# A change to a kernel

A Trainium2 kernel in raw Bass. Each change is traced through the code before it is run; then its result is given, and at the end why.

## The inputs

From the reference program:

~~~python
kernel_name = 'mk_seq_postln_d1_jaxref_r8_33ce8c'
_drawn_inputs = setup_inputs
def setup_inputs(seed: int=0):
    np.random.seed(seed)
    _w = jnp.asarray
    def _L0_attn_setup():
        import math
        import jax, jax.numpy as jnp
        import numpy as np
        B, C, D = (4, 256, 128)
        DQ = DV = 64
        H = 16
        key = jax.random.key(seed)
        kx, kq, kk, kv, kw = jax.random.split(key, 5)
        x = jax.random.normal(kx, (B, C, D), dtype=jnp.float32)
        Q = jax.random.normal(kq, (DQ, D, H), dtype=jnp.float32) / math.sqrt(D)
        K = jax.random.normal(kk, (DQ, D, H), dtype=jnp.float32) / math.sqrt(D)
        V = jax.random.normal(kv, (DV, D, H), dtype=jnp.float32) / math.sqrt(D)
        W = jax.random.normal(kw, (D, DV, H), dtype=jnp.float32) / math.sqrt(DV)
        return {'x': x, 'Q': Q, 'K': K, 'V': V, 'W': W}
    _L0_attn_in = _L0_attn_setup()
    def _L0_ffn_setup():
        import jax, jax.numpy as jnp
        import numpy as np
        TOP_K = 2
        key = jax.random.key(seed)
        k1, k2, k3, k4 = jax.random.split(key, 4)
        B, T, D, F, E = (2, 128, 128, 256, 8)
        x = jax.random.normal(k1, (B, T, D), dtype=jnp.float32)
        Wg = jax.random.normal(k2, (D, E), dtype=jnp.float32) * 0.02
        W1 = jax.random.normal(k3, (E, D, F), dtype=jnp.float32) * 0.02
        W2 = jax.random.normal(k4, (E, F, D), dtype=jnp.float32) * 0.02
        return {'x': x, 'Wg': Wg, 'W1': W1, 'W2': W2}
    _L0_ffn_in = _L0_ffn_setup()
    _d = {'L0_attn_x': _L0_attn_in['x'], 'L0_attn_Q': _L0_attn_in['Q'], 'L0_attn_K': _L0_attn_in['K'], 'L0_attn_V': _L0_attn_in['V'], 'L0_attn_W': _L0_attn_in['W'], 'L0_ffn_Wg': _L0_ffn_in['Wg'], 'L0_ffn_W1': _L0_ffn_in['W1'], 'L0_ffn_W2': _L0_ffn_in['W2']}
    _x0 = _d['L0_attn_x']
    _d['L0_attn_x'] = jax.random.normal(jax.random.fold_in(jax.random.key(seed), 1), (4, 512, 128), dtype=_x0.dtype)
    del _x0
    return _d
def setup_inputs(seed=0):
    import zlib
    import numpy as np
    out = dict(_drawn_inputs(seed))
    spreads = {}
    factors = {'L0_attn_Q': 8.0, 'L0_attn_K': 8.0}
    for name, (base, spread) in spreads.items():
        noise = np.random.default_rng([zlib.crc32(name.encode()), seed]).standard_normal(out[name].shape)
        drawn = base * np.exp(spread * noise) if base else spread * noise
        out[name] = jnp.asarray(drawn.astype(out[name].dtype))
    for name, factor in factors.items():
        out[name] = (out[name] * factor).astype(out[name].dtype)
    return out
~~~

## The kernel

This version passes the check below. Parts that the changes do not touch are left out, as marked.

~~~python
from contextlib import ExitStack
import concourse.bass as bass
from concourse import mybir
F32 = mybir.dt.float32
F32R = mybir.dt.float32r
F16 = mybir.dt.float16
BF16 = mybir.dt.bfloat16
U32 = mybir.dt.uint32
ALU = mybir.AluOpType
ACT = mybir.ActivationFunctionType
P = 128
BANK = 512
EPS = 1e-5
MASKED = -1e30
def post_ln_layer(nc, x, Q, K, V, W, Wg, W1, W2, out):
    B, T, D = x.shape
    DQ, _, H = Q.shape
    DV = V.shape[0]
    E, _, F = W1.shape
    QT = T // P
    HP = H // 2
    FT = E * F // P
    FPE = F // P
    TOP = 2
    NBLK = QT * (QT + 1) // 2
    VW = DV + 2
    UNITS = 2 * QT
    ROTATE, PREP_X1T, PREP_GATE, PREP_ROWS, OUT_AT = 6, 6, 9, 13, 3
    LAG = 3
    RING = 4
    QK_SCALE = (DQ / D) / DQ
    Z_SCALE = 1.0 / H
    assert E == HP and D == P and T == BANK and DQ == DV == 64 and E == 8 and HP == UNITS
    def blk(i, j):
        return i * (i + 1) // 2 + j
    S_PIECE = [0, 0, 1, 2]
    S_AT = [0, 256, 0, 0]
    S_COLS = [256, 256, 384, 512]
    PIECES = 3
    PT_PIECES = [(0, 4), (4, NBLK)]
    a_dram = nc.dram_tensor("a_parts", (H, P, 2 * P), F32).ap()
    xt_dram = nc.dram_tensor("xt_parts", (B, P, 2, T), F32).ap()
    x_tiles = x.rearrange("b (t p) d -> b p t d", p=P)
    w2_tiles = W2.rearrange("e (c f) d -> e f c d", f=P)
    out_tiles = out.rearrange("b (t p) d -> b p t d", p=P)
    with ExitStack() as ctx:
        def sb(name, shape, dt, c=ctx):
            return c.enter_context(nc.sbuf_tensor(name, shape, dt))
        def sem(name):
            return ctx.enter_context(nc.semaphore(name))
        ps_s = ctx.enter_context(nc.psum_tensor("ps_s", [P, 2, BANK], F32))
        ps_t = ctx.enter_context(nc.psum_tensor("ps_t", [P, 3, BANK], F32))
        ps_g = ctx.enter_context(nc.psum_tensor("ps_g", [P, BANK], F32))
        ps_y = ctx.enter_context(nc.psum_tensor("ps_y", [P, BANK], F32))
        ps_z = ctx.enter_context(nc.psum_tensor("ps_z", [P, BANK], F32))
        ident = sb("ident", [P, P], F32)
        mask = sb("mask", [P, T], F32)
        iota8 = sb("iota8", [P, QT, E], F32)
        eps_in = sb("eps_in", [P, 2, QT], F32)
        wg = sb("wg", [P, E], F32)
        vt = sb("vt", [P, 2, H * DV], F32R)
        wc = sb("wc", [P, 2, HP * D], F32R)
        w1 = sb("w1", [P, 2, E * F], F32R)
        w2 = sb("w2", [P, 2, FT * D], F32R)
        w_raw = sb("w_raw", [P, 2, E * F], F32)
        w_raw1, w_raw2 = w_raw[:, 0, :], w_raw[:, 1, :]
        zeros = sb("zeros", [P, BANK], F32)
        zeros_b = zeros[:, :].bitcast(BF16)
        v1 = sb("v1", [P, 2, QT, H, VW], BF16)
        v2 = sb("v2", [P, 2, QT, H, DV], BF16)
        v3 = sb("v3", [P, 2, QT, H, DV], BF16)
        v_rest = sb("v_rest", [P, 2, BANK], F32)
        g_hi = sb("g_hi", [P, 2, T], F32R)
        g_lo = sb("g_lo", [P, 2, T], F32R)
        p = sb("p", [P, 2, NBLK * P], F32)
        neg_max = sb("neg_max", [P, 2, QT], F32)
        x1 = sb("x1", [P, B, QT, D], F32)
        sel_raw = sb("sel_raw", [2 * E, E * P], F32)
        a_st = sb("a_st", [P, 2, 2 * P], F32R)
        xt = sb("xt", [P, 2, 2, T], F32R)
        xt_in = sem("xt_in")
        xv_in = sem("xv_in")
        x_in = sem("x_in")
        wz_in = sem("wz_in")
        x1_in = sem("x1_in")
        out_stored = sem("out_stored")
        wait_carrier = sem("wait_carrier")
        g_filled, g_hi_done, g_lo_done = sem("g_filled"), sem("g_hi_done"), sem("g_lo_done")
        s_filled, max_done, exp_done = sem("s_filled"), sem("max_done"), sem("exp_done")
        pt_filled, pt_hi_done, pt_lo_done = sem("pt_filled"), sem("pt_hi_done"), sem("pt_lo_done")
        pv_filled, recip_done, y_done = sem("pv_filled"), sem("recip_done"), sem("y_done")
        v_filled, v1_done, v_full_done = sem("v_filled"), sem("v1_done"), sem("v_full_done")
        v_rest_done, v2_done, v3_done = sem("v_rest_done"), sem("v2_done"), sem("v3_done")
        first_v1, first_rest, first_dve, first_pool = (sem("first_v1"), sem("first_rest"), sem("first_dve"),
                                                       sem("first_pool"))
        yt_filled, yt_hi_done, yt_lo_done = sem("yt_filled"), sem("yt_hi_done"), sem("yt_lo_done")
        z_step, zt_done, zn_filled, zn_taken = sem("z_step"), sem("zt_done"), sem("zn_filled"), sem("zn_taken")
        ln1_step, ln1_rstd = sem("ln1_step"), sem("ln1_rstd")
        x1t_filled, x1t_done, x1t_hi_done, x1t_lo_done = (sem("x1t_filled"), sem("x1t_done"), sem("x1t_hi_done"),
                                                          sem("x1t_lo_done"))
        logit_filled, gate_step, gate_exp = sem("logit_filled"), sem("gate_step"), sem("gate_exp")
        ct_filled, ct_done = sem("ct_filled"), sem("ct_done")
        sel_step = sem("sel_step")
        c_filled, c_done = sem("c_filled"), sem("c_done")
        up_filled, hid_done, hid_hi_done, hid_lo_done = (sem("up_filled"), sem("hid_done"), sem("hid_hi_done"),
                                                         sem("hid_lo_done"))
        down_step, col2_done, on_filled = sem("down_step"), sem("col2_done"), sem("on_filled")
        ln2_step, ln2_rstd, on_taken = sem("ln2_step"), sem("ln2_rstd"), sem("on_taken")
        def three_passes(dst, w_parts, m_parts, start=True, stop=True):
            for k, (a, b) in enumerate(((0, 0), (0, 1), (1, 0))):
                last = nc.tensor.matmul(dst, w_parts[a], m_parts[b], start=start and k == 0, stop=stop and k == 2)
            return last
        def wait_apart(dve, semaphore, value):
            dve.wait_ge(semaphore, value)
            dve.sem_inc(wait_carrier, 1)
        def row_max(dve, n, k, q, guard=None):
            if q == 0 and guard is not None:
                wait_apart(dve, pt_filled, guard)
            if q != 1:
                wait_apart(dve, s_filled, PIECES * n + S_PIECE[q] + 1)
            w = (q + 1) * P
            nc.vector.tensor_tensor_reduce(
                p[:, k, blk(q, 0) * P:(blk(q, q) + 1) * P],
                ps_s[:, (k + S_PIECE[q]) % 2, S_AT[q]:S_AT[q] + w], mask[:, T - w:T], -1.0, 3e38, ALU.add,
                ALU.min, neg_max[:, k, q:q + 1]).then_inc(max_done, 1)
        def scores(pe, n, k, slot, piece, guard):
            if guard is not None:
                pe.wait_ge(max_done, guard)
            for q in range(QT):
                if S_PIECE[q] == piece:
                    ins = three_passes(ps_s[:, (k + piece) % 2, S_AT[q]:S_AT[q] + S_COLS[q]],
                                       [g[:, k, q * P:(q + 1) * P] for g in (g_hi, g_lo)],
                                       [xt[:, slot, c, 0:S_COLS[q]] for c in range(2)])
            ins.then_inc(s_filled, 1)
        a_all = w_raw[:, :, :].bitcast(F32R).rearrange("p q (h k c) -> p (q h) k c", k=2, c=P)
        xt_rest = x1[:, :, :, :].bitcast(F32R).rearrange("p (b k) t d -> p b k (t d)", k=2)
        in_q, in_k, in_v, in_w, in_w12, in_wg = [
            sem(f"loaded_{n}") for n in ("q", "k", "v", "w", "w12", "wg")]
        in_x = [sem(f"loaded_x{b}") for b in range(B)]
        const_step = sem("const_step")
        setup_filled = sem("setup_filled")
        setup_hi = sem("setup_hi")
        setup_lo = sem("setup_lo")
# ... lines 144 to 149 left out
        with ExitStack() as sctx:
# ... lines 151 to 159 left out
            def setup_bank(k):
                return [ps_t[:, 0, :], ps_t[:, 1, :], ps_t[:, 2, :], ps_g[:, :], ps_y[:, :],
                        ps_z[:, :]][k % BANKS]
            BANKS = 6
            jobs = [("x", 0), ("a", 0), ("v", 0), ("v", 1), ("u", 0), ("u", 1), ("g", 0), ("u", 2), ("u", 3),
# ... lines 165 to 174 left out
            def done_by(kind, n):
                return splits.index((kind, n)) + 1
# ... lines 177 to 186 left out
            def job_in(k, kind):
                bank = setup_bank(k)
                return bank.rearrange("p (h d) -> p h d", h=4) if kind == "a" else bank
            def first_unit(u):
                return (v_rest[:, u % 2, :].rearrange("p (h v) -> p h v", v=DV),
                        (slice(None), 0, u // 2, slice(u % 2 * 8, u % 2 * 8 + 8)))
            with nc.Block() as block:
                @block.sync
                def _(sp):
                    sp.dma_start(x_raw[:, 0:QT, :], x_tiles[0]).then_inc(in_x[0], 16)
                    sp.dma_start(k_raw[:, :], K.rearrange("q d h -> q (d h)")).then_inc(in_k, 16)
                    for b in range(1, B):
                        sp.dma_start(x_raw[:, b * QT:(b + 1) * QT, :], x_tiles[b]).then_inc(in_x[b], 16)
                    sp.wait_ge(setup_lo, done_by("a", 0))
                    for k in range(2):
                        sp.dma_start(a_st[:, k, :].bitcast(F32),
                                     a_all[:, k].bitcast(F32).rearrange("p k c -> p (k c)")).then_inc(a_in[k], 16)
                    for n in range(H // 4):
                        sp.wait_ge(setup_lo, done_by("a", n))
                        sp.dma_start(a_dram[4 * n:4 * n + 4].rearrange("h p c -> p h c"),
                                     a_all[:, 4 * n:4 * n + 4].bitcast(F32).rearrange("p h k c -> p h (k c)")
                                     ).then_inc(a_out, 16)
                @block.gpsimd
                def _(pool):
                    pool.memset(ident[:, :], 0.0).then_inc(const_step, 1)
                    pool.wait_ge(const_step, 1)
                    pool.affine_select(out=ident[:, :], in_=ident[:, :], compare_op=ALU.not_equal, fill=1.0, base=0,
                                       pattern=[[-1, P]], channel_multiplier=1).then_inc(const_step, 1)
                    pool.memset(mask[:, :], 0.0).then_inc(const_step, 1)
                    pool.memset(eps_in[:, 1, :], -0.5).then_inc(const_step, 1)
                    pool.iota(iota8[:, :, :], pattern=[[0, QT], [1, E]], base=0, channel_multiplier=0,
                              allow_small_or_imprecise_dtypes=True).then_inc(const_step, 1)
                    pool.wait_ge(const_step, 3)
                    pool.affine_select(out=mask[:, T - P:T], in_=mask[:, T - P:T], compare_op=ALU.is_ge, fill=MASKED,
                                       base=0, pattern=[[-1, P]], channel_multiplier=1).then_inc(const_step, 1)
                    pool.memset(zeros[:, :], 0.0).then_inc(const_step, 1)
                    pool.memset(v1[:, :, :, :, DV:VW], 1.0).then_inc(const_step, 1)
                    pool.wait_ge(const_step, 8)
                    pool.wait_ge(in_w, 16)
                    for i in range(2):
                        hs = slice(i * 8, i * 8 + 8)
                        pool.tensor_tensor(w_h[:, :].rearrange("d (h v) -> d h v", h=H)[:, hs],
                                           wo_raw[:, :].rearrange("d (v h) -> d h v", h=H)[:, hs],
                                           zeros[:, :].rearrange("p (h v) -> p h v", v=DV),
                                           ALU.add).then_inc(w_sorted, 1)
                    for s, u in enumerate(range(0, UNITS, 2)):
                        rest, at = first_unit(u)
                        pool.wait_ge(first_rest, u + 1)
                        pool.tensor_tensor(v2[at], rest, zeros[:, :].rearrange("p (h v) -> p h v", v=DV),
                                           ALU.add).then_inc(first_pool, 1)
                        pool.wait_ge(first_pool, 2 * s + 1)
                        pool.tensor_tensor(v3[at], rest, v2[at], ALU.subtract).then_inc(first_pool, 1)
                @block.scalar
                def _(act):
                    act.dma_start(q_raw[:, :], Q.rearrange("q d h -> q (d h)")).then_inc(in_q, 16)
                    act.dma_start(v_raw[:, :], V.rearrange("v d h -> v (d h)")).then_inc(in_v, 16)
                    act.dma_start(wo_raw[:, :], W.rearrange("d v h -> d (v h)")).then_inc(in_w, 16)
                    act.dma_start(wg[:, :], Wg).then_inc(in_wg, 16)
                    act.wait_ge(const_step, 8)
                    for k, (kind, n) in enumerate(filling):
                        act.wait_ge(setup_filled, k + 1)
                        if kind == "u":
                            at = first_unit(n)[1]
                            nc.scalar.activation(v1[(*at, slice(0, DV))],
                                                 setup_bank(k).rearrange("p (h v) -> p h v", v=DV),
                                                 ACT.Copy).then_inc(first_v1, 1)
                        else:
                            dst, scale = job_out(kind, n, 0)
                            nc.scalar.activation(dst, job_in(k, kind), ACT.Copy, scale=scale).then_inc(setup_hi, 1)
                @block.vector
                def _(dve):
                    k = 0
                    for kind, n in jobs:
                        if kind == "s":
                            dve.wait_ge(const_step, 6)
                            for q in ((0, 1, 2) if n == 0 else (3,)):
                                row_max(dve, 0, 0, q)
                            continue
                        if kind == "u":
                            rest, at = first_unit(n)
                            if n >= 2 and n % 2 == 0:
                                dve.wait_ge(first_pool, n)
                            dve.wait_ge(first_v1, n + 1)
                            nc.vector.tensor_tensor(rest, setup_bank(k).rearrange("p (h v) -> p h v", v=DV),
                                                    v1[(*at, slice(0, DV))], ALU.subtract).then_inc(first_rest, 1)
                            if n % 2 == 1:
                                dve.wait_ge(first_rest, n + 1)
                                nc.vector.tensor_copy(v2[at], rest).then_inc(first_dve, 1)
                                dve.wait_ge(first_dve, n)
                                nc.vector.tensor_tensor(v3[at], rest, v2[at], ALU.subtract).then_inc(first_dve, 1)
                                dve.wait_ge(first_dve, n + 1)
                        else:
                            dve.wait_ge(setup_hi, done_by(kind, n))
                            dst, scale = job_out(kind, n, 1)
                            nc.vector.scalar_tensor_tensor(out=dst, in0=job_in(k, kind), scalar=scale,
                                                           in1=job_out(kind, n, 0)[0], op0=ALU.mult,
                                                           op1=ALU.subtract).then_inc(setup_lo, 1)
                        k += 1
                @block.tensor
                def _(pe):
                    pe.wait_ge(const_step, 2)
                    k = 0
                    for kind, n in jobs:
                        if kind == "s":
                            pe.wait_ge(setup_lo, done_by("g", 0))
                            for piece in ((0, 1) if n == 0 else (2,)):
                                scores(pe, 0, 0, 0, piece, 2 if piece == 2 else None)
                            continue
                        if k >= BANKS:
                            taken(pe, k - BANKS)
                        bank = setup_bank(k)
                        k += 1
                        if kind == "u":
                            if n < 2:
                                pe.wait_ge(setup_lo, done_by("v", n))
                            t = n // 2
                            last = three_passes(bank, [xt[:, 0, q, t * P:(t + 1) * P] for q in range(2)],
                                                [vt[:, q, n % 2 * BANK:(n % 2 + 1) * BANK] for q in range(2)])
                        elif kind == "g":
                            pe.wait_ge(a_in[n], 16)
                            pe.wait_ge(setup_lo, done_by("x", 0))
                            last = three_passes(bank, [a_st[:, n, q * P:(q + 1) * P] for q in range(2)],
                                                [xt[:, 0, q, :] for q in range(2)])
                        elif kind == "x":
                            pe.wait_ge(in_x[n], 16)
                            for t in range(QT):
                                last = nc.tensor.transpose(bank[:, t * P:(t + 1) * P], x_raw[:, n * QT + t, :],
                                                           ident[:, :])
                        elif kind == "a":
                            if n == 0:
                                pe.wait_ge(in_q, 16)
                                pe.wait_ge(in_k, 16)
                            for h in range(4):
                                last = nc.tensor.matmul(bank[:, h * P:(h + 1) * P], q_h[:, 4 * n + h, :],
                                                        k_h[:, 4 * n + h, :], start=True, stop=True)
                        elif kind == "v":
                            if n == 0:
                                pe.wait_ge(in_v, 16)
                            for h in range(8):
                                last = nc.tensor.transpose(bank[:, h * DV:(h + 1) * DV], v_h[:, 8 * n + h, :],
                                                           ident[0:DV, 0:DV])
                        else:
                            pe.wait_ge(w_sorted, 2)
                            for c in range(4):
                                last = nc.tensor.transpose(bank[:, c * P:(c + 1) * P],
                                                           w_h[:, (4 * n + c) * P:(4 * n + c + 1) * P], ident[:, :])
                        last.then_inc(setup_filled, 1)
# ... lines 334 to 336 left out
        ct = sb("ct", [2 * E, T], F32R)
# ... lines 338 to 345 left out
        yt_lo = sb("yt_lo", [P, T], F32R)
        col = sb("col", [P, T], F32)
        res = sb("res", [P, QT, D], F32)
        st = sb("st", [P, QT, 6], F32)
# ... lines 350 to 369 left out
        LN_STEPS = 1 + QT + QT + 1 + QT
        Z_STEPS = HP + 1
        V_BASE = 1
        GATE_SPLIT = 1 + QT + QT + 1 + 1 + TOP
        GATE_STEPS = 1 + QT + QT + 1 + 1 + TOP + 3 + TOP + 3
# ... lines 375 to 388 left out
        def experts(eng, stage):
            for s in range(ROTATE):
                stage(0, s, False)
            with eng.Fori(0, B - 1) as b:
                for s in range(ROTATE, FT + ROTATE):
                    stage(b, s, False)
            for s in range(ROTATE, FT + OUT_AT):
                stage(B - 1, s, True)
        with nc.Block() as block:
            @block.sync
            def _(sp):
# ... lines 400 to 433 left out
                def pair(b, i, last, final):
# ... lines 435 to 444 left out
                    if last:
                        sp.wait_ge(zn_taken, b + 1)
                        sp.dma_start(x_nat[:, :, :], x_tiles[b]).then_inc(x_in, 16)
                    if not (final and last):
                        for k in range(2):
                            load_a(n + k + 2, k, (2 * i + k + 4) % H)
# ... lines 451 to 464 left out
                def stage_x1(b):
                    sp.dma_start(x1_fix, x1[:, b, :, :].rearrange("p t d -> p (t d)")).then_inc(x1_in, 16)
# ... lines 467 to 475 left out
                def stage(b, s, final):
                    if s == PREP_X1T and not final:
                        sp.wait_ge(x1t_filled, b + 2)
                        stage_x1((b + 2) % B)
                    if s == FT + OUT_AT - final:
                        sp.wait_ge(ln2_step, LN_STEPS * (b + 1) + 1)
                        sp.dma_start(out_tiles[b], x2[:, :, :]).then_inc(out_stored, 16)
# ... lines 483 to 489 left out
            def _(pool):
                pool.memset(sel_raw[:, :], 0.0).then_inc(sel_step, 1)
                for r in range(2):
                    pool.wait_ge(sel_step, r + 1)
                    pool.affine_select(out=sel_raw[:, :].rearrange("p (e c) -> p e c", e=E),
                                       in_=sel_raw[:, :].rearrange("p (e c) -> p e c", e=E),
                                       compare_op=ALU.not_equal, fill=1.0, base=-r * E,
                                       pattern=[[-1, E], [0, P]], channel_multiplier=1).then_inc(sel_step, 1)
                pool.sem_inc(v_rest_done, V_BASE)
                pool.sem_inc(v2_done, V_BASE)
                pool.sem_inc(v3_done, V_BASE)
                def split_v(s, slot, t, half):
                    hs = bass.ds(half * 8, 8)
                    rest = v_rest[:, 0, :].rearrange("p (h v) -> p h v", v=DV)
                    pool.wait_ge(v3_done, s)
                    pool.wait_ge(v_full_done, s + 1)
                    pool.tensor_tensor(rest, v_full[:, :].rearrange("p (h v) -> p h v", v=DV),
                                       v1[:, slot, t, hs, 0:DV], ALU.subtract).then_inc(v_rest_done, 1)
                    pool.wait_ge(v_rest_done, s + 1)
                    pool.tensor_tensor(v2[:, slot, t, hs, :], rest,
                                       zeros[:, :].rearrange("p (h v) -> p h v", v=DV), ALU.add).then_inc(v2_done, 1)
                    pool.wait_ge(v2_done, s + 1)
                    pool.tensor_tensor(v3[:, slot, t, hs, :], rest, v2[:, slot, t, hs, :],
                                       ALU.subtract).then_inc(v3_done, 1)
                def split_w(c):
                    at = bass.ds(c * F, F)
                    for q, (w, raw) in enumerate(((w1, w_raw1), (w2, w_raw2))):
                        pool.wait_ge(w_hi, 2 * c + q + 1)
                        pool.tensor_tensor(w[:, 1, at], raw[:, at], w[:, 0, at], ALU.subtract).then_inc(w_lo, 1)
                def pair(b, i, last, final):
                    if not final:
                        split_v(b * UNITS + i - 2 + V_BASE, (b + 1) % 2, (i - 2) % QT, (i - 2) // QT)
                    else:
                        split_w(i - 2)
                        if last:
                            split_w(i - 1)
                            split_w(i)
                def rstd_of(step_sem, rstd_sem, b):
                    pool.wait_ge(step_sem, LN_STEPS * b + 2 + 2 * QT + (1 if step_sem is ln2_step else 0))
                    pool.tensor_tensor(rstd[:, :], eps_in[:, 0, :], eps_in[:, 1, :], ALU.pow).then_inc(rstd_sem, 1)
                def first_pair(b):
                    split_v(b * UNITS + UNITS - 2 + V_BASE, (b + 1) % 2, QT - 2, 1)
                def second_pair(b):
                    rstd_of(ln1_step, ln1_rstd, b)
                    split_v(b * UNITS + UNITS - 1 + V_BASE, (b + 1) % 2, QT - 1, 1)
                attention(pool, lambda: None, pair, first_pair, second_pair, lambda: rstd_of(ln1_step, ln1_rstd, B - 1))
                def stage(b, s, final):
                    if s < FT or not final:
                        pool.wait_ge(hid_hi_done, FT * b + s + 1)
                        if not isinstance(b, int) or b > 0 or s >= RING:
                            pool.wait_ge(down_step, FT * b + s - RING + 1)
                        pool.tensor_tensor(hid_lo[s % RING], hid[s % RING], hid_hi[s % RING],
                                           ALU.subtract).then_inc(hid_lo_done, 1)
                    if s == FT + OUT_AT - final:
                        rstd_of(ln2_step, ln2_rstd, b)
                experts(pool, stage)
            @block.scalar
            def _(act):
                def v_high(m, s, slot, t, half, bank):
                    hs = bass.ds(half * 8, 8)
                    act.wait_ge(v_filled, m + 1)
                    nc.scalar.activation(v1[:, slot, t, hs, 0:DV], bank.rearrange("p (h v) -> p h v", v=DV),
                                         ACT.Copy).then_inc(v1_done, 1)
                    act.wait_ge(v1_done, m + 1)
                    act.wait_ge(v3_done, s)
                    nc.scalar.activation(v_full[:, :], bank, ACT.Copy).then_inc(v_full_done, 1)
                def g_high(n, k):
                    act.wait_ge(g_filled, n + 1)
                    nc.scalar.activation(g_hi[:, k, :], ps_g[:, :], ACT.Copy).then_inc(g_hi_done, 1)
                def yt_high(b, c, bank):
                    act.wait_ge(yt_filled, b * HP + c + 1)
                    act.wait_ge(z_step, Z_STEPS * b + c + 1)
                    nc.scalar.activation(yt_hi[:, :], bank, ACT.Copy).then_inc(yt_hi_done, 1)
                def start():
                    act.sem_inc(g_hi_done, 2)
                    act.sem_inc(v1_done, UNITS)
                    act.sem_inc(v_full_done, V_BASE)
                    for k in range(2):
                        step(k, k, k)
                    second(0)
                    act.wait_ge(sel_step, 3)
                    nc.scalar.activation(sel[:, :], sel_raw[:, :], ACT.Copy).then_inc(sel_step, 1)
                def split_w(c):
                    at = bass.ds(c * F, F)
                    act.wait_ge(in_w12, 32 * c + 48)
                    for w, raw in ((w1, w_raw1), (w2, w_raw2)):
                        nc.scalar.activation(w[:, 0, at], raw[:, at], ACT.Copy).then_inc(w_hi, 1)
                def pt_high(n, k, c):
                    lo, hi = PT_PIECES[c]
                    act.wait_ge(pt_filled, 2 * n + c + 1)
                    nc.scalar.activation(pt_hi[:, k, lo * P:hi * P],
                                         ps_t[:, :, :].rearrange("p k c -> p (k c)")[:, lo * P:hi * P],
                                         ACT.Copy).then_inc(pt_hi_done, 1)
                def step(n, k, static_n=None, unit=None, split=(), chunk=None, z_of=None, ahead=True):
                    for q in range(QT):
                        act.wait_ge(max_done, n * QT + q + 1)
                        at = slice(blk(q, 0) * P, (blk(q, q) + 1) * P)
                        nc.scalar.activation(p[:, k, at], p[:, k, at], ACT.Exp, bias=neg_max[:, k, q:q + 1],
                                             scale=-1.0).then_inc(exp_done, 1)
                    if z_of is not None:
                        act.wait_ge(z_step, Z_STEPS * (z_of + 1))
                        nc.scalar.activation(col[:, :], ps_z[:, :], ACT.Copy).then_inc(zt_done, 1)
                    if ahead:
                        act.wait_ge(s_filled, PIECES * (n + 1))
                        g_high(n + 2, k)
                    if static_n is None:
                        act.wait_ge(pv_filled, n - 1)
                    pt_high(n, k, 0)
                    if chunk is not None:
                        yt_high(*chunk, ps_g[:, :])
                    pt_high(n, k, 1)
                    if unit is not None:
                        b, j = unit
                        v_high(b * UNITS + j + UNITS, b * UNITS + j + V_BASE, (b + 1) % 2, j % QT, j // QT,
                               ps_g[:, :])
                    for e in split:
                        split_w(e)
                def pair(b, i, last, final):
                    n = b * H + 2 * i
                    ahead = not (last and final)
                    step(n, 0, unit=None if final else (b, i - 2), split=(i - 2,) if final else (), ahead=ahead)
                    step(n + 1, 1, chunk=(b, i - 1), split=(i - 1, i) if final and last else (), ahead=ahead)
                def first_pair(b):
                    n = (b + 1) * H
                    step(n, 0, unit=(b, UNITS - 2))
                    step(n + 1, 1, chunk=(b, HP - 1))
                def second(b, unit=None, z_of=None):
                    step(b * H + 2, 0, unit=unit, z_of=z_of)
                    step(b * H + 3, 1, chunk=(b, 0))
                def second_pair(b):
                    second(b + 1, (b, UNITS - 1), b)
                def take_x1t(b):
                    act.wait_ge(x1t_filled, b + 1)
                    nc.scalar.activation(x1t[:, :], ps_g[:, :], ACT.Copy).then_inc(x1t_done, 1)
                def gate_part(b):
                    act.wait_ge(gate_step, GATE_STEPS * b + 2 + 2 * QT)
                    nc.scalar.activation(gate[:, 1, :], gate[:, 0, :], ACT.Exp).then_inc(gate_exp, 1)
                def take_ct(b):
                    act.wait_ge(ct_filled, b + 1)
                    nc.scalar.activation(ct[:, :], ps_y[0:2 * E, :], ACT.Copy).then_inc(ct_done, 1)
                def end():
                    act.wait_ge(v3_done, (B - 1) * UNITS + V_BASE)
                    take_x1t(0)
                    yt_high(B - 1, HP - 1, row_bank)
                    act.wait_ge(z_step, Z_STEPS * B)
                    nc.scalar.activation(col[:, :], ps_z[:, :], ACT.Copy).then_inc(zt_done, 1)
                    gate_part(0)
                    take_ct(0)
                attention(act, start, pair, first_pair, second_pair, end)
                def take_row(b, e):
                    act.wait_ge(c_filled, E * b + e + 1)
                    if not isinstance(b, int) or b > 0 or e >= 2:
                        act.wait_ge(hid_done, FT * b + (e - 1) * FPE)
                    nc.scalar.activation(c_row[e % 2], row_bank, ACT.Copy).then_inc(c_done, 1)
                def stage(b, s, final):
                    if s < FT or not final:
                        if s == 0:
                            take_row(b, 0)
                        if s % FPE == 1 and (s + 1 < FT or not final):
                            take_row(b, (s + 1) // FPE)
                        act.wait_ge(hid_done, FT * b + s + 1)
                        if not isinstance(b, int) or b > 0 or s >= RING:
                            act.wait_ge(down_step, FT * b + s - RING + 1)
                        nc.scalar.activation(hid_hi[s % RING], hid[s % RING], ACT.Copy).then_inc(hid_hi_done, 1)
                    if not final and s == PREP_X1T:
                        take_x1t(b + 1)
                    if not final and s == PREP_GATE:
                        gate_part(b + 1)
                    if not final and s == PREP_ROWS:
                        take_ct(b + 1)
                    if s == FT + OUT_AT - 1:
                        act.wait_ge(down_step, FT * (b + 1))
                        nc.scalar.activation(col[:, :], ps_z[:, :], ACT.Copy).then_inc(col2_done, 1)
                experts(act, stage)
            @block.vector
            def _(dve):
                def g_low(n, k):
                    dve.wait_ge(g_hi_done, n + 1)
                    nc.vector.tensor_tensor(g_lo[:, k, :], ps_g[:, :], g_hi[:, k, :],
                                            ALU.subtract).then_inc(g_lo_done, 1)
                def norm(n, k):
                    ps = ps_y[:, 0:QT * VW].rearrange("p (t c) -> p t c", c=VW)
                    dve.wait_ge(pv_filled, n + 1)
                    nc.vector.reciprocal(r_sum[:, :], ps[:, :, DV]).then_inc(recip_done, 1)
                    dve.wait_ge(recip_done, n + 1)
                    nc.vector.tensor_tensor(y[:, :, k * DV:(k + 1) * DV], ps[:, :, 0:DV],
                                            r_sum[:, :].unsqueeze(2).to_broadcast([P, QT, DV]),
                                            ALU.mult).then_inc(y_done, 1)
                def pt_low(n, k, c):
                    lo, hi = PT_PIECES[c]
                    dve.wait_ge(pt_hi_done, 2 * n + c + 1)
                    nc.vector.tensor_tensor(pt_lo[:, k, lo * P:hi * P],
                                            ps_t[:, :, :].rearrange("p k c -> p (k c)")[:, lo * P:hi * P],
                                            pt_hi[:, k, lo * P:hi * P], ALU.subtract).then_inc(pt_lo_done, 1)
                def yt_low(m, bank):
                    dve.wait_ge(yt_hi_done, m + 1)
                    nc.vector.tensor_tensor(yt_lo[:, :], bank, yt_hi[:, :], ALU.subtract).then_inc(yt_lo_done, 1)
                dve.sem_inc(ln2_step, 1)
                dve.sem_inc(zn_taken, 1)
                dve.sem_inc(on_taken, 1)
                def start():
                    dve.sem_inc(g_lo_done, 2)
                    step(0, 0, free=True, norm_before=False)
                    step(1, 1)
                    step(2, 0)
                    step(3, 1, chunk=0)
                def step(n, k, free=False, chunk=None, z_of=None, more=True, ahead=True, norm_before=True):
                    if more:
                        for q in range(QT - 1):
                            row_max(dve, n + 1, 1 - k, q, None if free else 2 * n)
                    if ahead:
                        g_low(n + 2, k)
                    pt_low(n, k, 0)
                    if more:
                        row_max(dve, n + 1, 1 - k, QT - 1)
                    if chunk is not None:
                        yt_low(chunk, ps_g[:, :])
                    pt_low(n, k, 1)
                    if z_of is not None:
                        first_residual(z_of)
                    if norm_before:
                        norm(n - 1, 1 - k)
                def pair(b, i, last, final):
                    n = b * H + 2 * i
                    ahead = not (last and final)
                    step(n, 0, ahead=ahead)
                    step(n + 1, 1, chunk=b * HP + i - 1, more=ahead, ahead=ahead)
                def residual(b, step_sem, src, shortcut, filled):
                    dve.wait_ge(filled, b + 1)
                    nc.vector.tensor_tensor(res[:, :, :], src.rearrange("p (t d) -> p t d", d=D), shortcut,
                                            ALU.add).then_inc(step_sem, 1)
                def moments(c, step_sem, taken):
                    wait_apart(dve, step_sem, c + 1)
                    dve.sem_inc(taken, 1)
                    for t in range(QT):
                        nc.vector.bn_stats(st[:, t, :], res[:, t, :]).then_inc(step_sem, 1)
                    wait_apart(dve, step_sem, c + 1 + QT)
                    for t in range(QT):
                        nc.vector.bn_aggr(mv[:, t, :], st[:, t, :]).then_inc(step_sem, 1)
                    dve.wait_ge(step_sem, c + 1 + 2 * QT)
                    nc.vector.tensor_scalar(eps_in[:, 0, :], mv[:, :, 1], EPS, None, ALU.add).then_inc(step_sem, 1)
                def normalise(b, step_sem, rstd_sem, dst, guard):
                    dve.wait_ge(rstd_sem, b + 1)
                    if guard is not None:
                        dve.wait_ge(*guard)
                    for t in range(QT):
                        nc.vector.tensor_scalar(dst[:, t, :], res[:, t, :], mv[:, t, 0:1], rstd[:, t:t + 1],
                                                ALU.subtract, ALU.mult).then_inc(step_sem, 1)
                def first_residual(b):
                    dve.wait_ge(x_in, 16 * (b + 1))
                    residual(b, ln1_step, ps_g[:, :], x_nat[:, :, :], zn_filled)
                def first_norm(b):
                    dve.wait_ge(xt_out, 16)
                    normalise(b, ln1_step, ln1_rstd, x1[:, b, :, :], None)
                def first_pair(b):
                    n = (b + 1) * H
                    step(n, 0)
                    step(n + 1, 1, chunk=b * HP + HP - 1)
                def second_pair(b):
                    n = (b + 1) * H + 2
                    step(n, 0, z_of=b)
                    moments(LN_STEPS * b, ln1_step, zn_taken)
                    step(n + 1, 1, chunk=(b + 1) * HP)
                    first_norm(b)
                def split_x1t(b):
                    slot = b % 2
                    dve.wait_ge(x1t_done, b + 1)
                    nc.vector.tensor_copy(x1t_parts[:, slot, 0, :], x1t[:, :]).then_inc(x1t_hi_done, 1)
                    dve.wait_ge(x1t_hi_done, b + 1)
                    nc.vector.tensor_tensor(x1t_parts[:, slot, 1, :], x1t[:, :], x1t_parts[:, slot, 0, :],
                                            ALU.subtract).then_inc(x1t_lo_done, 1)
                def choose(b, part=None):
                    g = [GATE_STEPS * b + (GATE_SPLIT if part == 1 else 0)]
                    def sync():
                        dve.wait_ge(gate_step, g[0])
                    def did(ins):
                        ins.then_inc(gate_step, 1)
                        g[0] = g[0] + 1
                    if part != 1:
                        largest(b, g, did, sync)
                    if part != 0:
                        weigh(b, g, did, sync)
                def largest(b, g, did, sync):
                    dve.wait_ge(logit_filled, b + 1)
                    did(nc.vector.tensor_copy(logit[:, :, :],
                                              ps_y[:, 0:QT * E].rearrange("p (t e) -> p t e", e=E)))
                    wait_apart(dve, gate_step, g[0])
                    for t in range(QT):
# ... lines 778 to 817 left out
                def stage(b, s, final):
                    if s < FT or not final:
                        dve.wait_ge(up_filled, FT * b + s + 1)
                        if s % FPE == 0:
                            dve.wait_ge(c_done, E * b + s // FPE + 1)
                        if not isinstance(b, int) or b > 0 or s >= RING:
                            dve.wait_ge(hid_lo_done, FT * b + s - RING + 1)
                        nc.vector.scalar_tensor_tensor(out=hid[s % RING], in0=up_bank[s % RING], scalar=0.0,
                                                       in1=c_row[s // FPE % 2], op0=ALU.max,
                                                       op1=ALU.mult).then_inc(hid_done, 1)
                    if not final and s == PREP_X1T:
                        split_x1t(b + 1)
                    if not final and s in (PREP_GATE, PREP_GATE + 2):
                        choose(b + 1, (s - PREP_GATE) // 2)
                    if s == FT + OUT_AT - final:
                        residual(b, ln2_step, ps_g[:, :], x1[:, b, :, :], on_filled)
                        moments(LN_STEPS * b + 1, ln2_step, on_taken)
                    if s == FT + OUT_AT + 1 or (final and s == FT + OUT_AT - 1):
                        normalise(b, ln2_step, ln2_rstd, x2[:, :, :], (out_stored, (b + 1) * 16))
                experts(dve, stage)
            @block.tensor
            def _(pe):
# ... lines 840 to 843 left out
                def p_transpose(n, k, q, first):
                    pe.wait_ge(exp_done, n * QT + q + 1)
                    for j in range(q + 1):
                        m = blk(q, j)
                        if not first and m == 0:
                            pe.wait_ge(pt_lo_done, 2 * n - 1)
                        if not first and m == 4:
                            pe.wait_ge(pt_lo_done, 2 * n)
                        ins = nc.tensor.transpose(ps_t[:, m // 4, (m % 4) * P:(m % 4 + 1) * P],
# ... lines 853 to 871 left out
                def open_z():
                    nc.tensor.matmul(ps_z[:, :], zeros_b[:, 0:P], zeros_b[:, 0:T], start=True,
                                     stop=False).then_inc(z_step, 1)
                def z_product(m, last):
                    pe.wait_ge(wz_in, (m + 1) * 16)
                    pe.wait_ge(yt_lo_done, m + 1)
                    three_passes(ps_z[:, :], [wz[:, q, :] for q in range(2)], [yt_hi[:, :], yt_lo[:, :]],
                                 start=False, stop=last).then_inc(z_step, 1)
                def step(n, k, h, slot, next_slot=None, ahead_slot=None, before=True, before_slot=None, v_guard=None,
# ... lines 881 to 895 left out
                    p_transpose(n, k, QT - 1, static_n == 0)
                    if ahead_slot is not None and (unit is not None or chunk is not None):
                        pe.wait_ge(g_lo_done, n + 3)
                    if z_end is not None:
# ... lines 900 to 912 left out
                        pe.wait_ge(ln1_step, LN_STEPS * z_end + 1)
                        v_unit(*unit)
                def v_unit(b, j):
                    pe.wait_ge(xv_in, (b * UNITS + j + 1) * 16)
                    three_passes(ps_g[:, :], [xv[:, q, :] for q in range(2)],
                                 [vt[:, q, bass.ds(j // QT * BANK, BANK)] for q in range(2)]).then_inc(v_filled, 1)
                def natural_z(b):
                    pe.wait_ge(zt_done, b + 1)
                    for t in range(QT):
                        ins = nc.tensor.transpose(ps_g[:, t * P:(t + 1) * P], col[:, t * P:(t + 1) * P], ident[:, :])
                    ins.then_inc(zn_filled, 1)
                def start():
                    pe.sem_inc(g_filled, 2)
                    pe.sem_inc(v_filled, UNITS)
                    open_z()
                    step(0, 0, 0, 0, next_slot=0, ahead_slot=0, before=False, static_n=0)
                    step(1, 1, 1, 0, next_slot=0, ahead_slot=0, static_n=1)
                    step(2, 0, 2, 0, next_slot=0, ahead_slot=0)
                    step(3, 1, 3, 0, next_slot=0, ahead_slot=0, chunk=0)
                def v_split(b, j):
                    return b * UNITS + j + V_BASE + 1
                def pair(b, i, last, final):
                    n = b * H + 2 * i
                    slot, other = b % 2, (b + 1) % 2
                    if last and not final:
                        pe.wait_ge(xt_in, (b + 1) * 16)
                    ahead = (None if final else other) if last else slot
                    pe.wait_ge(v3_done, b * UNITS + V_BASE)
                    step(n, 0, 2 * i, slot, next_slot=slot, ahead_slot=ahead, unit=None if final else (b, i - 2),
                         z_before=b * HP + i - 2)
                    step(n + 1, 1, 2 * i + 1, slot, next_slot=ahead, ahead_slot=ahead,
                         free_g=None if final else v_split(b, i - 2), chunk=b * HP + i - 1)
                def first_pair(b):
                    n = (b + 1) * H
                    slot, other = b % 2, (b + 1) % 2
                    step(n, 0, H, other, next_slot=other, ahead_slot=other, before_slot=slot, unit=(b, UNITS - 2),
                         z_before=(b + 1) * HP - 2)
                    step(n + 1, 1, 1, other, next_slot=other, ahead_slot=other, free_g=v_split(b, UNITS - 2),
                         v_guard=b * UNITS + QT + V_BASE, chunk=(b + 1) * HP - 1)
                def second_pair(b):
                    n = (b + 1) * H + 2
                    other = (b + 1) % 2
                    step(n, 0, 2, other, next_slot=other, ahead_slot=other, unit=(b, UNITS - 1),
                         z_before=(b + 1) * HP - 1, z_end=b)
                    step(n + 1, 1, 3, other, next_slot=other, ahead_slot=other, free_g=v_split(b, UNITS - 1),
                         chunk=(b + 1) * HP)
                def x1_transpose(b):
                    pe.wait_ge(x1_in, 16 * (b + 1))
                    for t in range(QT):
                        ins = nc.tensor.transpose(ps_g[:, t * P:(t + 1) * P], x1_fix[:, t * P:(t + 1) * P],
                                                  ident[:, :])
                    ins.then_inc(x1t_filled, 1)
                def logits(b):
                    pe.wait_ge(x1t_done, b + 1)
                    for t in range(QT):
                        ins = nc.tensor.matmul(ps_y[:, t * E:(t + 1) * E], x1t[:, t * P:(t + 1) * P], wg[:, :],
                                               start=True, stop=True)
                    ins.then_inc(logit_filled, 1)
                def comb_transpose(b):
                    pe.wait_ge(gate_step, GATE_STEPS * (b + 1))
                    for t in range(QT):
                        ins = nc.tensor.transpose(ps_y[0:2 * E, t * P:(t + 1) * P],
                                                  comb_parts[:, t, :].bitcast(F32), ident[:, :])
                    ins.then_inc(ct_filled, 1)
                def end():
                    n = B * H - 1
                    pe.wait_ge(y_done, n)
                    pv(n, H - 1, 1, (B - 1) % 2)
                    z_product(B * HP - 2, False)
                    x1_transpose(0)
                    yt_chunk(B * HP - 1, row_bank)
                    pe.wait_ge(in_wg, 16)
                    logits(0)
                    z_product(B * HP - 1, True)
                    natural_z(B - 1)
                    comb_transpose(0)
                attention(pe, start, pair, first_pair, second_pair, end)
                def up(b, s):
                    if s % FT == 0:
                        pe.wait_ge(x1t_lo_done, b + s // FT + 1)
                    if not isinstance(b, int) or b > 0 or s >= RING:
                        pe.wait_ge(hid_done, FT * b + s - RING + 1)
                    f = s % FT
                    three_passes(up_bank[s % RING], [w1[:, c, f * P:(f + 1) * P] for c in range(2)],
                                 [x1t_parts[:, (b + s // FT) % 2, c, :] for c in range(2)]).then_inc(up_filled, 1)
                def weights_row(b, e):
                    if e % E == 0:
                        pe.wait_ge(ct_done, b + e // E + 1)
                    if not isinstance(b, int) or b > 0 or e >= 1:
                        pe.wait_ge(c_done, E * b + e)
                    else:
                        pe.wait_ge(yt_lo_done, B * HP)
                    nc.tensor.matmul(row_bank, sel[:, e % E * P:(e % E + 1) * P], ct[:, :], start=True,
                                     stop=True).then_inc(c_filled, 1)
                def down(b, s):
                    pe.wait_ge(hid_lo_done, FT * b + s + 1)
                    if s == FT:
                        pe.wait_ge(col2_done, b + 1)
                    f = s % FT
                    three_passes(ps_z[:, :], [w2[:, c, f * P:(f + 1) * P] for c in range(2)],
                                 [hid_hi[s % RING], hid_lo[s % RING]], start=f == 0,
                                 stop=f == FT - 1).then_inc(down_step, 1)
                def stage(b, s, final):
                    if s < FT or not final:
                        up(b, s)
                        if s == 0:
                            weights_row(b, 0)
                        if s % FPE == 1 and (s + 1 < FT or not final):
                            weights_row(b, (s + 1) // FPE)
                    if s >= LAG:
                        down(b, s - LAG)
                    if not final and s == PREP_X1T:
                        pe.wait_ge(zn_taken, B + 1)
                        pe.wait_ge(on_taken, b + 1)
                        x1_transpose(b + 1)
                    if not final and s == PREP_X1T + 1:
                        logits(b + 1)
                    if not final and s == PREP_ROWS:
                        comb_transpose(b + 1)
                    if s == FT + OUT_AT - final:
                        pe.wait_ge(col2_done, b + 1)
                        for t in range(QT):
                            ins = nc.tensor.transpose(ps_g[:, t * P:(t + 1) * P], col[:, t * P:(t + 1) * P],
                                                      ident[:, :])
                        ins.then_inc(on_filled, 1)
                pe.wait_ge(w_lo, 2 * HP)
                pe.wait_ge(sel_step, 4)
                experts(pe, stage)
_INS = ['L0_attn_x', 'L0_attn_Q', 'L0_attn_K', 'L0_attn_V', 'L0_attn_W', 'L0_ffn_Wg', 'L0_ffn_W1', 'L0_ffn_W2']
_OUTS = [((4, 512, 128), 'float32')]
def kernel(**inputs):
    import numpy as _np
    import concourse.bacc as _bacc
    from concourse import mybir as _mybir
    from concourse.bass_utils import run_bass_kernel_spmd as _run
    nc = _bacc.Bacc("TRN2", target_bir_lowering=False, num_devices=1)
    arrays, args = {}, []
    for name in _INS:
        a = _np.ascontiguousarray(inputs[name])
        arrays[f"in_{name}_dram"] = a
        args.append(nc.dram_tensor(f"in_{name}_dram", a.shape, _mybir.dt.from_np(a.dtype), kind="ExternalInput").ap())
    for i, (shape, dtype) in enumerate(_OUTS):
        dt = _mybir.dt.from_np(_np.dtype(dtype))
        args.append(nc.dram_tensor(f"out_{i}_dram", shape, dt, kind="ExternalOutput").ap())
    post_ln_layer(nc, *args)
    r = _run(nc, [arrays], core_ids=[0])
    got = tuple(r.results[0][f"out_{i}_dram"] for i in range(len(_OUTS)))
    return got[0]
~~~

## The check

Each version is built for the chip and then run in the instruction-level simulator with its race detector on. The run must end, and the outputs must be finite and agree with the reference within bounds. A version can fail by a data race, a semaphore race, a deadlock, NaN or inf, wrong values, a read of memory that it has not written, or a refusal by the build. The simulator fills memory that was never written with NaN and refuses most reads of bytes that still belong to an earlier tile. The race detector takes semaphore waits and drains, with what follows from them, as order. Queue order serves between TensorE's matmuls and transposes, except in the row-tile case below; on another engine it does not order a compute instruction's write after an earlier compute instruction's read, whatever the distance. It also counts as data races, when nothing orders them, two engines on one PSUM bank and 32-partition quadrant, reads included; two matmuls from different row tiles of one tiling mode into one bank and quadrant; and two Pool instructions in which different Q7 cores both read or both write the same 16 partitions, the cores being counted from each operand's start partition. A wait on an engine's compute instruction covers its earlier compute instructions. Most reads of SBUF or PSUM bytes last written under another tensor's name are refused, padding included.

## Change 1, to the kernel above

~~~diff
--- before.py
+++ after.py
@@ -25,7 +25,7 @@
     NBLK = QT * (QT + 1) // 2
     VW = DV + 2
     UNITS = 2 * QT
-    ROTATE, PREP_X1T, PREP_GATE, PREP_ROWS, OUT_AT = 6, 6, 9, 13, 3
+    ROTATE, PREP_X1T, PREP_GATE, PREP_ROWS, OUT_AT = 6, 6, 8, 12, 3
     LAG = 3
     RING = 4
     QK_SCALE = (DQ / D) / DQ
@@ -642,6 +642,9 @@
                         act.wait_ge(hid_done, FT * b + (e - 1) * FPE)
                     nc.scalar.activation(c_row[e % 2], row_bank, ACT.Copy).then_inc(c_done, 1)
                 def stage(b, s, final):
+                    if s == FT + OUT_AT - 1:
+                        act.wait_ge(down_step, FT * (b + 1))
+                        nc.scalar.activation(col[:, :], ps_z[:, :], ACT.Copy).then_inc(col2_done, 1)
                     if s < FT or not final:
                         if s == 0:
                             take_row(b, 0)
@@ -657,9 +660,6 @@
                         gate_part(b + 1)
                     if not final and s == PREP_ROWS:
                         take_ct(b + 1)
-                    if s == FT + OUT_AT - 1:
-                        act.wait_ge(down_step, FT * (b + 1))
-                        nc.scalar.activation(col[:, :], ps_z[:, :], ACT.Copy).then_inc(col2_done, 1)
                 experts(act, stage)
             @block.vector
             def _(dve):
~~~

### Trace

1. The diff, hunk by hunk.
 - Constants: `PREP_GATE` goes from 9 to 8 and `PREP_ROWS` from 13 to 12. This moves `gate_part` (ACT), `choose` (DVE), `comb_transpose` (PE) and `take_ct` (ACT). It touches `gate`, `ps_y`, `ct`, `gate_step`, `gate_exp`, `ct_filled` and `ct_done`.
 - ACT `stage`: the block at `s == FT + OUT_AT - 1`, which copies `ps_z` to `col` and increments `col2_done`, is added at the top.
 - The same block is removed from the end of ACT `stage`.

2. Sizes: FT = 8*256/128 = 16, FPE = 2, RING = 4, LAG = 3. `experts` runs s = 0..5 with b = 0, then s = 6..21 for each looped b, then s = 6..18 with final true.

3. Moved `col` copy, s = 18. Could the earlier `act.wait_ge(down_step, FT * (b + 1))` block ACT for ever? PE stage 18 runs `up(b, 18)`, needing `hid_done` 16b+15, then `down(b, 15)`, needing `hid_lo_done` 16b+16. Pool's item 15 needs `hid_hi` 15, which ACT issued at s = 15. Nothing there needs ACT's `hid_hi` 18, so the wait is met.

4. Is `col` or `ps_z` exposed by the move? PE stage 19 runs `down(b, 16)`, which has `pe.wait_ge(col2_done, b + 1)` before it reopens `ps_z`. The earlier transposes that read `col` precede `down(b, 15)` on PE, so the `down_step` wait covers them. In the final pass s = 18 has no other ACT work at that stage. This move closes on those waits.

5. `PREP_GATE` = 8. DVE's `choose` runs at s = 8 (part 0) and s = 10 (part 1). `largest` waits `logit_filled`, raised by `logits(b + 1)` at PE stage 7. DVE's `hid` 8 needs `up_filled` 16b+9 from PE stage 8, which follows `logits`, and `c_done` 8b+5 from ACT stage 7. ACT's `gate_part` at s = 8 waits `gate_step` at 10 past the base, and part 0 supplies 13 (`GATE_SPLIT`). The bodies of `largest` and `weigh` are partly left out, but the relative spacing of the DVE and ACT calls is unchanged. No cycle shows in the printed lines.

6. `PREP_ROWS` = 12, completion. PE's `comb_transpose(b + 1)` waits `gate_step` at `GATE_STEPS * (b + 2)`, completed by `choose` part 1 at DVE stage 10. DVE reaches that with `up` 10 from PE stage 10. `ps_y` was read by the logit copy earlier in that `gate_step` sequence. So the transpose can run and `ct_filled` rises.

7. Is the old `ct` still needed when `take_ct(b + 1)` overwrites it? The buffer is `ct = sb("ct", [2 * E, T], F32R)`, one slot. Its readers are `nc.tensor.matmul(row_bank, sel[...], ct[:, :], ...)` in `weights_row`. The call is `if s % FPE == 1 ...: weights_row(b, (s + 1) // FPE)`, so for looped b:
 - s = 7 gives row 4;
 - s = 11 gives row 6;
 - s = 13 gives row 7, the last row of layer item b;
 - s = 15 gives row 8, which is row 0 of b+1 and waits `ct_done` b+2.
 Row 7 therefore reads batch b's `ct` at PE stage 13.

8. Before the change, PE stage 13 issued row 7, then `down(b, 10)`, then `comb_transpose(b + 1)`. The increment of `ct_filled` followed row 7's read, and ACT's `act.wait_ge(ct_filled, b + 1)` covered it. After the change, `comb_transpose(b + 1)` is at the end of PE stage 12, before row 7. ACT at s = 12 takes `ct_filled` b+2 and writes `ct`, with row 7 not yet behind that increment.

9. Does some other wait order row 7 against that write? Before row 7, PE stage 13 runs `up(b, 13)`, which waits `hid_done` 16b+10, from DVE stage 9. Row 7 waits `c_done` 8b+7, raised by `take_row` of row 6 at ACT stage 11, before `take_ct`. `ct_done` is waited only when `e % E == 0`, and 7 is not. In the other direction, `take_ct` waits on nothing later than `ct_filled`; ACT's `hid_hi` 12 waits `down_step` 16b+9, from stage 11. Neither access is ordered with the other. This already holds at b = 0.

10. Consequence by value: if ACT writes first, row 7 of b takes expert 7's gate weights of b+1, which would be wrong values in the looped batches. Which one lands first depends on timing; the unordered pair exists on every schedule.

11. Weighing: the `col` move closes, and the gate move shows no cycle. The `ct` overwrite by ACT against PE's row 7 read is an unordered write and read of one SBUF buffer in the first `Fori` trip, met before the wrong values could be compared at the end. The forecast is a data race on `ct`, with wrong values as the secondary symptom.

Verdict before the run: it fails with a data race (chance of passing: 3 in 100).

### Result

The version failed with a data race.

~~~text
RaceCondition: Single-core race (core 0)
WRITE(ct) without proper synchronization with prior op READ(ct) which is PE instruction #4660, but this WRITE is only synchronized with PE instructions through #4656.
Prior Instruction I-7766 :  PE Matmult wait:S[c_done]>=R[PE_tmp_7763] out=[dt.float32@ps_s_set:[[1024, 128], [1, 512]]] in=[dt.float32r@ct_set:[[512, 16], [1, 512]], dt.float32r@sel_set+896:[[1024, 16], [1, 128]]] start_tensor_calc=True stop_tensor_calc=True tile_size=(32, 128) tile_position=(0, 0)  update:S[c_filled]++1
Current Instruction I-2510 : ACT Activation wait:S[ct_filled]>=R[Activation_tmp_2444] out=[dt.float32r@ct_set:[[512, 16], [1, 512]]] in=[dt.float32@ps_y_set:[[512, 16], [1, 512]], 0, 1, 0] func=ActivationFunctionType.Copy  update:S[ct_done]++1
~~~

## Trying a fix

Step 9 found it: `sel_set+896` is 7 * 128, hence row 7. PE #4656 is the last transpose under `ct_filled`; three `up` matmuls precede #4660. ACT's `ct` write must wait `c_filled` at `E * b + E`, which keeps both earlier stages.

~~~diff
--- before.py
+++ after.py
@@ -660,4 +660,5 @@
                         gate_part(b + 1)
                     if not final and s == PREP_ROWS:
+                        act.wait_ge(c_filled, E * b + E)
                         take_ct(b + 1)
                 experts(act, stage)
~~~

Row 7 itself raises `c_filled` to 8b + 8, so its read precedes the write. ACT at s = 12 now waits into PE stage 13, which up to row 7 needs only `hid_done` 16b + 10 and `c_done` 8b + 7; both come earlier. Row 8 waits for `ct_done`, so its increment follows the wait. No cycle shows. The remaining risk is a hidden fault in the left-out gate code, and it looks small. Chance of passing: 90 in 100.

The patched version passed the check.

The pass bears out that `ct` lacked only an order after row 7's read; the patched version was not run on a chip. The patch cures the fault and keeps `PREP_GATE` 8, `PREP_ROWS` 12 and the moved `col` copy, none of them tested alone. It gives up the overlap of ACT's `ct` write with PE stage 13 up to row 7. Setting only `PREP_ROWS` back to 13 is another place to mend.

## Why change 1 failed

The deciding rule comes from the code and the check: the write of a one-slot buffer by one engine needs a wait that covers its last reader on another engine. Before the change `ct_filled` gave that cover, because `comb_transpose(b + 1)` stood after row 7 on PE, and the Trainium skill's TensorE page states that matmuls start and complete in program order. The skill's architecture page says that engines run independently and that unsynchronised access is a real hazard, so a chip could feed row 7 the next batch's weights (not run).

The trace in hindsight. Steps 7 to 9 decided it, and they hold: row 7 falls at stage 13, the transpose at stage 12, and no other wait orders the pair.

The message settles the pair and the row. It does not print the loop trip; the first `Fori` trip is the trace's inference. Step 5 leaned on `largest` and `weigh`, partly left out, and said so. The wrong values of step 10 were never seen, as the first run stopped at the race. The patched version passed with the moved `col` copy and the earlier gate work in place, which agrees with steps 3 to 6. Its transpose still comes before row 7, so the new `c_filled` wait alone orders the write of `ct` after row 7's read.

To carry over. When a stage constant moves the producer of a single-slot buffer such as `ct` earlier, list the stage of every remaining reader of the old contents. Check that a wait before the overwrite still covers the last of them, directly or through other waits; the increment may be the last reader's own.
